# A change to a kernel

A Trainium2 kernel in raw Bass. Each change is traced through the code before it is run; then its result is given, and at the end why.

## The inputs

From the reference program:

~~~python
kernel_name = 'mk_vit_tower_d1_tok_img256_r4_ca8fe8'
~~~

The reference program's inputs, by name, type and shape:

~~~text
x: float32 [16, 1, 224, 224]
L0_tok_W: float32 [64, 64]
L0_tok_b: float32 [64]
L0_attn_Wk: float32 [64, 64]
L0_attn_Wq: float32 [64, 64]
L0_attn_Wv: float32 [64, 64]
L0_attn_Wlr: float32 [64, 1]
L0_attn_blr: float32 [1]
L0_attn_Ws: float32 [2, 64, 64]
L0_attn_bs: float32 [2, 64]
L0_ffn_ln1_w: float32 [64]
L0_ffn_ln2_w: float32 [64]
L0_ffn_wq: float32 [64, 64]
L0_ffn_wk: float32 [32, 64]
L0_ffn_wv: float32 [32, 64]
L0_ffn_wo: float32 [64, 64]
L0_ffn_router_w: float32 [8, 64]
L0_ffn_w1: float32 [8, 170, 64]
L0_ffn_w2: float32 [8, 64, 170]
L0_ffn_w3: float32 [8, 170, 64]
~~~

## The kernel

This version passes the check below. Parts that the changes do not touch are left out, as marked.

~~~python
from contextlib import ExitStack
import numpy as np
import concourse.bass as bass
from concourse import mybir
F32 = mybir.dt.float32
F32R = mybir.dt.float32r
BF16 = mybir.dt.bfloat16
ALU = mybir.AluOpType
ACT = mybir.ActivationFunctionType
AX = mybir.AxisListType
IMAGES = 16
SIDE = 28
TOK = SIDE * SIDE
TP = 112
NT = TOK // TP
D = 64
PATCH = 8
NH, NKV, HD = 4, 2, 16
QK = (NH + NKV) * HD
# ... lines 20 to 30 left out
Q_ROWS = 96
# ... lines 32 to 37 left out
C_FOLD = C_DEN + 128
C_LOW64 = C_FOLD + 64
C_LOW32 = C_LOW64 + 1
C_MAXROW = C_LOW32 + 1
C_RANK = C_MAXROW + NH
C_HALF = C_RANK + NT * NE
C_ALL = C_HALF + NT
def shape_constants():
# ... lines 46 to 48 left out
    for out in range(3):
        for r in range(128):
            part, d = (r % 64) // 16, r % 16
            src = (out * 2 + r // 64) * HD + d
# ... lines 53 to 59 left out
    for r in range(128):
        c[32 * (r // 32) + HD, C_DEN + r // 32] = 1
    c[:, C_FOLD:C_FOLD + 64] = np.concatenate([np.eye(64), np.eye(64)])
    c[64:, C_LOW64] = -1
    c[32:64, C_LOW32] = -1
    for h in range(NH):
# ... lines 66 to 68 left out
    inv = 1.0 / 10000.0 ** (np.arange(0, HD, 2, dtype=np.float32) / HD)
    freqs = np.outer(np.arange(TOK, dtype=np.float32), inv)
    emb = np.concatenate([freqs, freqs], -1)
    sign = np.where(np.arange(HD) < HD // 2, -1, 1).astype(np.float32)
    cos = np.tile(np.cos(emb).T, (NH + NKV, 1))
    sin = np.tile((np.sin(emb) * sign).T, (NH + NKV, 1))
# ... lines 75 to 80 left out
        self.bank = bank
class Steps:
    def __init__(self, eng, sem):
        self.eng, self.sem, self.start, self.n, self.base = eng, sem, 0, 0, 0
    def round(self, i, per):
        self.n, self.base = 0, self.start + i * per
    def link(self, ins):
        self.n += 1
        ins.then_inc(self.sem, 1)
        self.eng.wait_ge(self.sem, self.base + self.n)
def vit_block(nc, A):
    ctx = ExitStack()
    with ctx:
# ... lines 94 to 98 left out
        rope = sb("rope", [QK, 2, TOK])
        sel = sb("sel", [128, 6, 128], F32R)
# ... lines 101 to 112 left out
        NA = 2 * QK + NKV * HD
# ... lines 114 to 124 left out
        wo = sb("wo", [128, D])
        hx_store = nc.dram_tensor("hx_store", (TP, IMAGES, 2 * NT * D), F32, kind="Internal").ap()
        gacc = sb("gacc", [D + 1, 2, D])
        gtmp = sb("gtmp", [D + 1, 2, D])
        pv = sb("pv", [128, TOK])
        patch = pv[0:D + 1, :]
# ... lines 131 to 144 left out
        h2_held, x2_held = sb("h2_held", [TP, NT, D]), sb("x2_held", [TP, NT, D])
        rest = sb("rest", [TP, NT, D])
        sq2 = sb("sq2", [TP, NT, D])
        st2 = sb("st2", [TP, 8, NT])
        xd2 = sb("xd2", [TP, NT, 2, D])
        xd = sb("xd", [TP, NT, 2, D])
        xh = sb("xh", [128, TOK], F32R)
        xs = sb("xs", [128, TOK], F32R)
        xm = sb("xm", [128, TOK], F32R)
        xmh = sb("xmh", [128, TOK], F32R)
        qk = sb("qk", [QK, TOK])
        qkh = sb("qkh", [QK, TOK], F32R)
        qkl = sb("qkl", [QK, TOK], F32R)
        qx = sb("qx", [Q_ROWS, NH, TOK], F32R)
        kx = sb("kx", [Q_ROWS, NKV, TOK], F32R)
        v1 = sb("v1", [TP, NT, NKV, 32])
        mx = sb("mx", [TP, NT, 32])
        pt = sb("pt", [128, 2, NH, TOK])
        mraw = pt[:].rearrange("p a h n -> p (a h n)")[:, 0:2 * PAIRS * PAIR_W]
        rden = sb("rden", [TP, NT, NH])
        ke2 = sb("ke2", [TP, NT, D + 2])
        yn = sb("yn", [128, TOK])
        qk_sin = yn[0:QK, :]
        rt = sb("rt", [TP, 8, NT, NE])
        wt = sb("wt", [TP, NT, 40])
        wth = xmh[0:40, :]
# ... lines 171 to 181 left out
        for s in range(2):
            hid = [hh[0:TP, k // 3, k % 3, :].rearrange("p (t f) -> p t f", f=D) for k in range(6)]
            IM.append(Image(
                patch=(patch, yn[0:D + 1, :])[s], hx_row=(hx_row, hx_b)[s],
                h=(h_in, hx_b[:, 0:NT * D].rearrange("p (t f) -> p t f", f=D))[s],
                x1=(x1, hx_b[:, NT * D:].rearrange("p (t f) -> p t f", f=D))[s],
                xt=(xt[:], cols(xd))[s], at=(at[:], cols(xd2))[s],
# ... lines 189 to 191 left out
                dz=(dz[:], rows(su, 1))[s], dz1=(dz1[:], rows(bw, 0))[s], st=(st, st2)[s], bank=4 * s))
        P = ctx.enter_context(nc.psum_tensor("P", [128, 8, BANK], F32))
        flat = P[:, :, :].rearrange("p b n -> p (b n)")
        def tiles(b):
            return P[0:TP, b, 0:NT * D].rearrange("p (t f) -> p t f", f=D)
        def tok_cols(c):
            t0, t1 = CHUNKS[c]
            return slice(t0 * TP, t1 * TP)
# ... lines 200 to 208 stand in the diff
                next(stages[which], None)
# ... lines 210 to 244 stand in the diff
            sig1 keys_saved alr_ready si1_ready slope1_ready a1_ready values_read z2_ps sig2 si2_ready
            slope2_ready dz2_ready da_ps dz1_ready grad_ps dve_steps grads_summed pool_steps""".split()
        S1 = [{n: sem(f"{n}_{s}") for n in in_first} for s in range(2)]
        def first_pass(eng, image):
# ... lines 249 to 255 stand in the diff
                             (wk_t[:], A["wk_t"]), (wq_t[:], A["wq_t"]), (w1l_t[:], A["w1l_t"]), (ws[:], A["ws"]),
                             (wproj[:, 64:193], A["wproj"]), (wqproj[:, D:], A["wqp"]),
                             (araw[0:64, :], A["attnw"]), (araw[64:128, :], A["attnw"]),
# ... lines 259 to 261 left out
                             (w2[:], A["w2"]), (wo[:], A["wo"])):
                sp.dma_start(dst, src).then_inc(S["loaded"], 16)
            with sp.Fori(0, IMAGES // 2) as r:
# ... lines 265 to 272 left out
            for s in range(2):
                sp.wait_ge(S1[s]["hx_stored"], 16 * (IMAGES // 2) + 16)
# ... lines 275 to 279 left out
            def result_out(i):
                sp.wait_ge(S["out_ready"], i + 2)
# ... lines 282 to 284 left out
            with sp.Fori(0, IMAGES - 3) as i:
                result_out(i)
                hx_in(i + 3)
            for i in range(IMAGES - 3, IMAGES):
                result_out(i)
            sp.wait_ge(S["out_sent"], 16 * IMAGES + 16)
        N_LOADS = 19
        @block.gpsimd
        def _(pool):
            setting = Steps(pool, S["pool_set"])
            settings = [(v1[:], 0.0), (mx[:], 0.0), (wt[:], 0.0), (gacc[:], 0.0),
                        (kx[64:96, :, :].bitcast(F32), 1.0), (wproj[:, 193:194], 0.0),
                        (v1[:, :, :, HD:HD + 1], 1.0)]
# ... lines 298 to 305 left out
            def image(r, s):
# ... lines 307 to 310 left out
                for layer, (given, out, done) in enumerate((("si1_ready", m.sp1, "slope1_ready"),
# ... lines 312 to 314 left out
                    nc.gpsimd.tensor_tensor(out, m.si, m.sg, ALU.mult).then_inc(S["pool_steps"], 1)
                    nc.gpsimd.tensor_tensor(m.sq, m.si, m.sg, ALU.add).then_inc(S["pool_steps"], 1)
# ... lines 317 to 324 left out
            def memory(i):
# ... lines 326 to 330 left out
            def prepare(i):
                pool.wait_ge(S["xd_ps"], 2 * i + 1)
                pool.sem_inc(S["waited"], 1)
                nc.gpsimd.memset(qx[64:96, :, :].bitcast(F32), 0.0).then_inc(S["qx_zero"], 1)
                pool.wait_ge(S["qx_zero"], i + 1)
                yield
            def maxima(i):
                yield
            def scores(i):
                for n, (kb, q0, q1) in enumerate(PIECES):
                    if q0 == kb * TP:
                        for hp in range(2):
                            pool.wait_ge(S["exp_done"], i * 22 + 2 * n + hp + 1)
                            pool.sem_inc(S["waited"], 1)
                            d = pt[0:TP, kb % 2, 2 * hp:2 * hp + 2, kb * TP:(kb + 1) * TP]
                            nc.gpsimd.affine_select(out=d, in_=d, compare_op=ALU.is_ge, fill=0.0, base=0,
                                                    pattern=[[0, 2], [1, TP]], channel_multiplier=-1
# ... lines 348 to 361 stand in the diff
                        if p == 0:
                            pool.sem_inc(S["waited"], 1)
                            ins = nc.gpsimd.tensor_copy(zacc[:, cols], zz[:, g % 2, 0:w])
                        else:
                            ins = nc.gpsimd.tensor_tensor(zacc[:, cols], zacc[:, cols], zz[:, g % 2, 0:w], ALU.add)
                        ins.then_inc(S["z_added"], 1)
                        pool.wait_ge(S["z_added"], 8 * j + g + 1)
                    yield
            second_pass(pool, memory, prepare, maxima, scores, after, experts)
        @block.tensor
        def _(pe):
            mm = nc.tensor.matmul
            def transposes(src, rows, b, ready):
                pe.sem_inc(S["waited"], 1)
                for c, (t0, t1) in enumerate(CHUNKS):
                    for t in range(t0, t1):
                        last = nc.tensor.transpose(P[0:rows, b + c, (t - t0) * TP:(t - t0 + 1) * TP],
                                                   src(t), ident[0:TP, 0:TP])
                    last.then_inc(ready, 1)
            pe.wait_ge(S["loaded"], 16 * N_LOADS)
            pe.wait_ge(S["set_done"], 1)
            mm(P[0:D, 0, 0:D], wk_t[:], ws[0:D, 0, :], start=True, stop=True).then_inc(S["wz0_ps"], 1)
            pe.wait_ge(S["wproj_ready"], 1)
            def tiled(b, lhs, rhs, ready):
                for t in range(NT):
                    last = mm(P[0:TP, b, t * D:(t + 1) * D], lhs(t), rhs, start=True, stop=True)
                last.then_inc(ready, 1)
            def image(r, s):
# ... lines 390 to 394 left out
                tiled(b, lambda t: m.patch[:, tile(t)], tokw[:], S["h_ps"])
# ... lines 396 to 400 left out
                for t in range(NT):
                    o = b * BANK + t * 256
                    last = mm(flat[0:TP, o:o + 194], m.xt[:, tile(t)], wproj[:], start=True, stop=True)
# ... lines 404 to 409 left out
                tiled(b + 2, lambda t: m.at[:, tile(t)], ws[:, 1, :], S["z2_ps"])
# ... lines 411 to 413 left out
                for t in range(NT):
                    mm(P[0:D + 1, b + 3, 256 + D:256 + 2 * D], m.a1[:, t, 0:D + 1], m.dz[:, t, :],
# ... lines 416 to 418 left out
                tiled(b + 2, lambda t: m.xt[0:D, tile(t)], w1l_t[:], S["da_ps"])
# ... lines 420 to 422 left out
                for t in range(NT):
                    last = mm(P[0:D + 1, b + 3, 256:256 + D], m.ke[:, t, 0:D + 1], m.dz1[:, t, :],
# ... lines 425 to 429 left out
            mm(P[0:D, 0, 0:D], wq_t[:], nws[0:D, 0, :], start=True, stop=True).then_inc(S["wz_ps"], 1)
# ... lines 431 to 433 left out
            def turned(src):
                return lambda t: src[:, t, :, :].rearrange("p a f -> p (a f)")
            def memory(i):
# ... lines 437 to 440 left out
                for t in range(NT):
                    last = mm(flat[0:TP, 4 * BANK + t * 128:4 * BANK + t * 128 + 128], xt[:, t * TP:(t + 1) * TP],
# ... lines 443 to 449 left out
                tiled(4, lambda t: at[:, t * TP:(t + 1) * TP], nws[:, 1, :], S["pre_ps"])
                yield
                pe.wait_ge(S["z2_used"], i + 1)
# ... lines 453 to 490 stand in the diff
                    for h in range(NH):
                        n = qt * NH + h
                        o = (n % 2) * BANK if qt < 4 else 0
                        if n >= 2:
                            pe.wait_ge(S["smax_read"], 28 * i + n - (1 if qt < 4 else 0))
                        keys = (qt + 1) * TP
                        for k0 in range(0, keys, BANK):
                            k1 = min(keys, k0 + BANK)
                            diag = max(k0, qt * TP)
                            mm(flat[0:TP, o + k0:o + k1], qx[:, h, qt * TP:keys], kx[:, h // 2, k0:k1],
                               start=True, stop=diag >= k1)
                            if diag < k1:
# ... lines 503 to 509 stand in the diff
                    for t in range(t0, t1):
                        last = mm(P[64:96, c, (t - t0) * TP:(t - t0 + 1) * TP], mx[:, t, :], ident[0:TP, 0:TP],
                                  start=True, stop=True)
# ... lines 513 to 515 left out
                def weights(n):
                    kb, q0, q1 = PIECES[n]
                    for hp in range(2):
# ... lines 519 to 521 left out
                        for j in range(2):
                            last = mm(P[0:TP, (m % 2) * 2 + j, 0:q1 - q0], kx[:, hp, kb * TP:(kb + 1) * TP],
                                      qx[:, 2 * hp + j, q0:q1], start=True, stop=True)
                        last.then_inc(S["st_ps"], 1)
                def values(n):
# ... lines 527 to 530 left out
                    c = q0 >= 448
                    for h in range(NH):
                        last = mm(P[32 * h:32 * h + 32, 6 + c, q0 - 448 * c:q1 - 448 * c], v1[:, kb, h // 2, :],
                                  pt[0:TP, kb % 2, h, q0:q1], start=(kb == 0), stop=(kb == (6 if c else 3)))
                    last.then_inc(S["pv_ps"], 1)
                weights(0)
                pe.wait_ge(S["out_ready"], i + 1)
                yield
                for n in range(1, len(PIECES) + 1):
                    if n < len(PIECES):
                        weights(n)
                    values(n - 1)
                    yield
# ... lines 544 to 564 stand in the diff
                    c, p, k = n // 12, n // 3 % 4, n % 3
                    m = TAIL_W if k == 2 else MAIN
                    for b, ready, freed in ((2, "h1_ps", "silu_done"), (4, "h3_ps", "hh_ready")):
# ... lines 568 to 570 left out
                        for w in (wmh, wml):
                            last = mm(P[0:m, b + n % 2, 0:width(c)], w[:, o:o + m], xm[:, tok_cols(c)],
                                      start=(w is wmh), stop=(w is wml))
                        last.then_inc(S[ready], 1)
                def down(g):
                    c, p = g // 4, g % 4
                    w = width(c)
                    if g >= 1:
                        pe.wait_ge(S["bw_saved"], 8 * j + g)
                    mm(P[:, 7, 0:w], selp[:, p, :], wts[:, tok_cols(c)], start=True,
# ... lines 581 to 584 left out
                    for e in range(2):
                        mm(P[64 * e:64 * e + 64, 6, 0:w], w2[:, 3 * p + e, :], hh[:, g % 2, e, 0:w], start=True,
                           stop=False)
                    for e in range(2):
# ... lines 589 to 608 stand in the diff
                pe.wait_ge(S["z_added"], 8 * j + 8)
                for t in range(NT):
                    last = mm(P[0:TP, 6, t * D:(t + 1) * D], zacc[:, t * TP:(t + 1) * TP],
# ... lines 612 to 614 left out
            second_pass(pe, memory, prepare, maxima, scores, after, experts)
        @block.scalar
        def _(act):
            copy = lambda out, in_: nc.scalar.activation(out, in_, ACT.Copy)
            def evacuate(dst, rows, b, ps, ready, i, per, n):
                for c in range(2):
                    act.wait_ge(S[ps], i * per + n + c)
                    copy(dst[0:rows, tok_cols(c)], P[0:rows, b + c, 0:width(c)]).then_inc(S[ready], 1)
            act.wait_ge(S["set_done"], 1)
            def image(r, s):
                m, S = IM[s], S1[s]
                b = m.bank
                def evacuate(dst, n):
                    for c in range(2):
                        act.wait_ge(S["xt_ps"], 6 * r + n + c)
                        copy(dst[0:D, tok_cols(c)], P[0:D, b + c, 0:width(c)]).then_inc(S["xt_ready"], 1)
                act.wait_ge(S["h_ps"], r + 1)
                act.wait_ge(S["hx_stored"], 16 * r + 16)
                copy(m.h, tiles(b)).then_inc(S["h_saved"], 1)
                yield
                evacuate(m.xt, 1)
# ... lines 636 to 642 left out
                evacuate(m.at, 3)
# ... lines 644 to 646 left out
                nc.scalar.activation(m.sg, tiles(b + 2), ACT.Sigmoid).then_inc(S["sig2"], 1)
                yield
                evacuate(m.xt, 5)
                yield
            first_pass(act, image)
            def memory(i):
                evacuate(xt, D, 4, "pre_ps", "ar_ready", i, 6, 1)
# ... lines 654 to 656 left out
                nc.scalar.activation(sg[:], zq[:, :, 0:D], ACT.Tanh, scale=0.5).then_inc(S["tanh_z"], 1)
                yield
                evacuate(at, D, 4, "pre_ps", "ar_ready", i, 6, 4)
                yield
                act.wait_ge(S["pre_ps"], 6 * i + 6)
                nc.scalar.activation(sg[:], tiles(4), ACT.Tanh, scale=0.5).then_inc(S["tanh_z2"], 1)
                yield
# ... lines 664 to 682 stand in the diff
                act.wait_ge(S["mxt_ps"], 2 * i + 1)
                for h in range(NH):
                    nc.scalar.activation(qx[64:96, h, tok_cols(0)], P[64:96, 0, 0:width(0)], ACT.Copy,
                                         scale=con[64:96, C_MAXROW + h:C_MAXROW + h + 1]
                                         ).then_inc(S["mrow_act"], 1)
                for n, (kb, q0, q1) in enumerate(PIECES):
                    if kb >= 2:
                        act.wait_ge(S["pv_ps"], 11 * i + first_piece(kb - 1))
                    for hp in range(2):
                        m = 2 * n + hp
                        act.wait_ge(S["st_ps"], 22 * i + m + 1)
                        b = (m % 2) * 2
                        nc.scalar.activation(pt[0:TP, kb % 2, 2 * hp:2 * hp + 2, q0:q1],
# ... lines 696 to 714 stand in the diff
                        act.wait_ge(S["h1_ps"], 24 * j + n + 1)
                        if n >= 2:
# ... lines 717 to 725 stand in the diff
                        if g >= 2:
                            act.wait_ge(S["z_ready"], 8 * j + g - 1)
                        copy(bw[:, g % 2, 0:w], P[:, 7, 0:w]).then_inc(S["bw_saved"], 1)
                    yield
            second_pass(act, memory, prepare, maxima, scores, after, experts)
        @block.vector
        def _(dve):
# ... lines 733 to 737 left out
            def mean_rstd(src, centre, var, rstd, n, link, st=st, sq=sq[:], xc=xc[:]):
                if centre:
                    link(V.reduce_sum(st[:, 0, :], src, axis=AX.X))
                    link(V.tensor_scalar(st[:, 1, :], st[:, 0, :], 1.0 / D, None, ALU.mult))
                    link(V.tensor_tensor(xc, src, over_tiles(st[:, 1, :]), ALU.subtract))
                    src = xc
                link(V.tensor_tensor(sq, src, src, ALU.mult))
                link(V.reduce_sum(st[:, 5, :], sq, axis=AX.X))
                V.tensor_scalar(st[:, 2, :], st[:, 5, :], 1.0 / D, EPS_LN if centre else EPS_RMS, ALU.mult,
                                ALU.add).then_inc(var, 1)
# ... lines 748 to 750 left out
            V.tensor_copy(sel[:], con[:, C_SELH:C_SELH + 768].rearrange("p (o r) -> p o r", o=6))
# ... lines 752 to 754 left out
            for raw, hi, lo, ln in ((araw, wah, wal, 0), (rraw, wrh, wrl, 1), (mraw, wmh, wml, 1)):
                link(V.tensor_scalar(raw[:], raw[:], lnw[:, ln:ln + 1], None, ALU.mult))
# ... lines 757 to 767 left out
            dve.sem_inc(S["out_ready"], 1)
            chains = [Steps(dve, S1[s]["dve_steps"]) for s in range(2)]
            def image(r, s):
                m, S = IM[s], S1[s]
                chains[s].round(r, D1)
# ... lines 773 to 776 left out
                V.tensor_tensor(m.x1, m.xc, over_tiles(m.st[:, 3, :]), ALU.mult).then_inc(S["x1_ready"], 1)
# ... lines 778 to 781 left out
                V.tensor_tensor(m.si, pr[:, :, 0:D], m.sg, ALU.mult).then_inc(S["si1_ready"], 1)
                dve.wait_ge(S["si1_ready"], r + 1)
                V.tensor_tensor(m.a1[:, :, 0:D], m.ke[:, :, 0:D], m.si, ALU.add).then_inc(S["a1_ready"], 1)
# ... lines 785 to 787 left out
                link(V.tensor_scalar(m.st[:, 6, :], m.st[:, 4, :], MAX_ALR * 2.0 / D, None, ALU.mult))
# ... lines 789 to 791 left out
                V.tensor_tensor(m.si, tiles(b + 2), m.sg, ALU.mult).then_inc(S["si2_ready"], 1)
                dve.wait_ge(S["si2_ready"], r + 1)
                link(V.tensor_tensor(m.xc, m.xc, m.si, ALU.add))
                link(V.tensor_tensor(m.dp, m.xc, over_tiles(m.st[:, 6, :]), ALU.mult))
                dve.wait_ge(S["slope2_ready"], r + 1)
                V.tensor_tensor(m.dz, m.dp, m.sp2, ALU.mult).then_inc(S["dz2_ready"], 1)
# ... lines 798 to 800 left out
                link(V.tensor_tensor(m.xc, tiles(b + 2), m.dp, ALU.add))
                V.tensor_tensor(m.dz1, m.xc, m.sp1, ALU.mult).then_inc(S["dz1_ready"], 1)
                yield
                dve.wait_ge(S["grad_ps"], r + 1)
                V.tensor_tensor(gacc[:], gacc[:], P[0:D + 1, b + 3, 256:256 + 2 * D].rearrange(
                    "p (l n) -> p l n", l=2), ALU.add).then_inc(S["grads_summed"], 1)
                dve.wait_ge(S["grads_summed"], r + 2)
                assert chains[s].n == D1, chains[s].n
                yield
            first_pass(dve, image)
            link(V.tensor_scalar(gtmp[:], gacc[:], -1.0, None, ALU.mult))
            link(V.tensor_tensor(gtmp[:], gacc[:], gtmp[:], ALU.max))
            link(V.tensor_scalar(gtmp[:], gtmp[:], EPS_ADAM, None, ALU.add))
            link(V.reciprocal(gtmp[:], gtmp[:]))
            link(V.tensor_tensor(gtmp[:], gacc[:], gtmp[:], ALU.mult))
            link(V.tensor_scalar(gtmp[:], gtmp[:], LR, None, ALU.mult))
            link(V.tensor_scalar(nws[:], ws[:], 1.0 - LR * WD, None, ALU.mult))
# ... lines 818 to 823 left out
            def normed(src, i, link, stats, squares, var, rstd, count, dup, ready):
                mean_rstd(src, False, S[var], S[rstd], count, link, stats, squares)
                V.tensor_tensor(dup[:], src.unsqueeze(2).broadcast_to([TP, NT, 2, D]),
                                stats[:, 3, :].unsqueeze(2).unsqueeze(3).broadcast_to([TP, NT, 2, D]),
                                ALU.mult).then_inc(S[ready], 1)
            def low_parts(dst, high, low, b, given, ready, i):
                r = dst.shape[0]
                for c in range(2):
                    dve.wait_ge(S[given], 2 * i + c + 1)
                    V.scalar_tensor_tensor(dst[:, tok_cols(c)], high[:, tok_cols(c)].bitcast(F32),
                                           con[0:r, low:low + 1], P[0:r, b + c, 0:width(c)], ALU.mult,
                                           ALU.add).then_inc(S[ready], 1)
            pre = Steps(dve, S["pre_steps"])
            post = Steps(dve, S["post_steps"])
            route = Steps(dve, S["route_steps"])
            def memory(i):
                pre.round(i, D_MEMORY)
                yield
                zq = flat[0:TP, 4 * BANK:4 * BANK + NT * 128].rearrange("p (t f) -> p t f", f=128)
                dve.wait_ge(S["tanh_z"], i + 1)
                pre.link(V.scalar_tensor_tensor(sq[:], sg[:], 1.0, zq[:, :, 0:D], ALU.add, ALU.mult))
                V.scalar_tensor_tensor(a1[:, :, 0:D], sq[:], 0.5, zq[:, :, D:], ALU.mult,
                                       ALU.add).then_inc(S["a1_used"], 1)
                dve.wait_ge(S["a1_used"], i + 1)
                pre.link(V.tensor_tensor(h2[:], a1[:, :, 0:D], h_in, ALU.add))
# ... lines 849 to 851 left out
                dve.wait_ge(S["tanh_z2"], i + 1)
                V.scalar_tensor_tensor(sq[:], sg[:], 1.0, tiles(4), ALU.add, ALU.mult).then_inc(S["z2_used"], 1)
                dve.wait_ge(S["z2_used"], i + 1)
                pre.link(V.scalar_tensor_tensor(h2[:], sq[:], 0.5, h2[:], ALU.mult, ALU.add))
                yield
                mean_rstd(h2[:], True, S["var_pre"], S["rstd_pre"], 2 * i + 1, pre.link)
                pre.link(V.tensor_tensor(x2[:], xc[:], over_tiles(st[:, 3, :]), ALU.mult))
                normed(x2[:], i, pre.link, st, sq[:], "var_pre", "rstd_pre", 2 * i + 2, xd, "xd_ready")
                assert pre.n == D_MEMORY, pre.n
                yield
            def prepare(i):
                low_parts(xs, xh, C_LOW64, 0, "xh_ready", "xs_ready", i)
# ... lines 864 to 883 stand in the diff
                        n = qt * NH + h
                        dve.wait_ge(S["smax_ps"], 28 * i + n + 1)
# ... lines 886 to 892 stand in the diff
                dve.wait_ge(S["held"], i + 1)
                dve.wait_ge(S["mxt_ps"], 2 * i + 2)
                for h in range(NH):
                    V.tensor_scalar(qx[64:96, h, tok_cols(1)], P[64:96, 1, 0:width(1)],
                                    con[64:96, C_MAXROW + h:C_MAXROW + h + 1], None,
                                    ALU.mult).then_inc(S["mrow_dve"], 1)
                yield
            rank = con[0:TP, C_RANK:C_RANK + NT * NE].rearrange("p (t e) -> p t e", e=NE)
            def after(i):
# ... lines 902 to 924 stand in the diff
                dve.wait_ge(S["logit_ps"], i + 1)
                lg = P[0:TP, 7, 0:NT * NE].rearrange("p (t e) -> p t e", e=NE)
                link(V.reduce_max(st2[:, 0, :], lg, axis=AX.X))
                V.tensor_tensor(rs(0), lg, over_tiles(st2[:, 0, :], NE), ALU.subtract).then_inc(S["logit_read"], 1)
                yield
                dve.wait_ge(S["exp_r"], i + 1)
# ... lines 931 to 936 stand in the diff
                    link(V.tensor_tensor(rs(3), src, over_tiles(st2[:, 4 + k, :], NE), ALU.is_equal))
                    link(V.tensor_tensor(rs(3), rs(3), rank, ALU.mult))
                    link(V.reduce_max(st2[:, 6, :], rs(3), axis=AX.X))
                    link(V.tensor_tensor(rs(4 + k), rank, over_tiles(st2[:, 6, :], NE), ALU.is_equal))
                    if k == 0:
                        link(V.scalar_tensor_tensor(rs(2), rs(4), -2.0, rs(1), ALU.mult, ALU.add))
                        src = rs(2)
                    yield
                link(V.tensor_tensor(rs(5), rs(5), rs(4), ALU.add))
                link(V.tensor_tensor(rs(1), rs(1), rs(5), ALU.mult))
                link(V.reduce_sum(st2[:, 6, :], rs(1), axis=AX.X))
                link(V.tensor_scalar(st2[:, 6, :], st2[:, 6, :], EPS_TOP, None, ALU.add))
                link(V.reciprocal(st2[:, 6, :], st2[:, 6, :]))
                link(V.tensor_tensor(wt[:, :, 0:NE], rs(1), over_tiles(st2[:, 6, :], NE), ALU.mult))
                V.tensor_copy(wt[:, :, 32:40], wt[:, :, 0:NE]).then_inc(S["wt_ready"], 1)
                yield
                low_parts(wts, wth, C_LOW32, 6, "wth_ready", "wts_ready", i)
# ... lines 954 to 962 stand in the diff
                        g = n // 3
                        dve.wait_ge(S["silu_done"], 24 * j + n + 1)
                        dve.wait_ge(S["h3_ps"], 24 * j + n + 1)
                        if g >= 2:
                            dve.wait_ge(S["y_ps"], 8 * j + g - 1)
# ... lines 968 to 975 stand in the diff
                        if g >= 2:
                            dve.wait_ge(S["z_added"], 8 * j + g - 1)
                        V.tensor_tensor(zz[:, g % 2, 0:w], bw[:, g % 2, 0:w], P[:, 6, 0:w],
                                        ALU.mult).then_inc(S["z_ready"], 1)
                    yield
                dve.wait_ge(S["fold_ps"], j + 1)
# ... lines 982 to 988 stand in the diff
    return next(n for n, p in enumerate(PIECES) if p[0] == kb)
def lay_out(x, L0_tok_W, L0_tok_b, L0_attn_Wk, L0_attn_Wq, L0_attn_Wv, L0_attn_Wlr, L0_attn_blr, L0_attn_Ws,
# ... lines 991 to 993 left out
    patches = x.reshape(IMAGES, n, PATCH, n, PATCH).transpose(2, 4, 0, 1, 3).reshape(D, IMAGES * TOK)
# ... lines 995 to 999 left out
    half = HD // 2
    swap = (np.arange(QK) // HD) * HD + (np.arange(QK) % HD + half) % HD
# ... lines 1002 to 1015 left out
    wo = zero(128, D)
    for h in range(NH):
        wo[32 * h:32 * h + HD] = L0_ffn_wo[:, h * HD:(h + 1) * HD].T
    con, rope = shape_constants()
    out = {
        "con": con, "rope": rope, "patches": patches,
# ... lines 1022 to 1026 left out
        "w13": w13, "w2": w2, "wo": wo,
    }
    return {k: np.ascontiguousarray(v) for k, v in out.items()}
def kernel(**inputs):
# ... lines 1031 to 1035 left out
    out = nc.dram_tensor("out_tokens", (IMAGES * TOK, D), F32, kind="ExternalOutput").ap()
# ... lines 1037 to 1039 left out
    return r.results[0]["out_tokens"].reshape(IMAGES, TOK, D)
~~~

## The check

Each version is built for the chip and then run in the instruction-level simulator with its race detector on. The run must end, and the outputs must be finite and agree with the reference within bounds. A version can fail by a data race, a semaphore race, a deadlock, NaN or inf, wrong values, a read of memory that it has not written, or a refusal by the build. The simulator fills memory that was never written with NaN and refuses most reads of bytes that still belong to an earlier tile. The race detector takes semaphore waits and drains, with what follows from them, as order. Queue order serves between TensorE's matmuls and transposes, except in the row-tile case below; on another engine it does not order a compute instruction's write after an earlier compute instruction's read, whatever the distance. It also counts as data races, when nothing orders them, two engines on one PSUM bank and 32-partition quadrant, reads included; two matmuls from different row tiles of one tiling mode into one bank and quadrant; and two Pool instructions in which different Q7 cores both read or both write the same 16 partitions, the cores being counted from each operand's start partition. A wait on an engine's compute instruction covers its earlier compute instructions. Most reads of SBUF or PSUM bytes last written under another tensor's name are refused, padding included.

## Change 1, to the kernel above

~~~diff
--- before.py
+++ after.py
@@ -200,9 +200,11 @@
         def width(c):
             return (CHUNKS[c][1] - CHUNKS[c][0]) * TP
         def spread_rows(copy, o, c):
-            dst, first, b = kx if o == 2 else qx, 0 if o == 2 else 2 * o, (2 * o + c) % 4
+            dst, first, b = kx if o == 2 else qx, 0 if o == 2 else 2 * o, c
             copy(dst[0:64, first, tok_cols(c)], P[0:64, b, 0:width(c)])
             return copy(dst[0:64, first + 1, tok_cols(c)], P[64:128, b, 0:width(c)])
+        def is_image(i, which):
+            return isinstance(i, int) and i == which
         def in_turn(*stages):
             order, stages = stages[0], list(stages[1:])
             for which in order:
@@ -210,35 +212,34 @@
             for stage in stages:
                 for _ in stage:
                     pass
-        def second_pass(eng, memory, prepare, maxima, scores, after, experts):
-            experts_and_maxima = [0, 1] * 28
-            scores_and_memory = [0, 0, 1] * 6
-            after_and_prepare = [0, 1] * 4
+        def second_pass(eng, memory, prepare, maxima, scores, after, experts, sum_up=lambda i: None):
+            scores_and_memory = [0, 1, 0, 1, 0, 0, 1, 0, 0, 1, 0, 1]
+            experts_and_rest = [0, 1, 0, 1, 0, 2, 0, 1, 0, 2, 0, 1, 2, 0, 2, 0, 1, 2, 0, 2, 0, 2] + [0, 3] * 20
             def round_(i, first=False, last=False):
                 if first:
                     in_turn([], memory(i))
                     in_turn([], prepare(i))
                     in_turn([], maxima(i))
-                else:
-                    in_turn(experts_and_maxima, experts(i - 1), maxima(i))
+                before = iter(()) if first else experts(i - 1)
                 if last:
                     in_turn([], scores(i))
-                    in_turn([], after(i))
-                    in_turn([], experts(i))
+                    in_turn(experts_and_rest, before, after(i), iter(()), iter(()))
                 else:
                     in_turn(scores_and_memory, scores(i), memory(i + 1))
-                    in_turn(after_and_prepare, after(i), prepare(i + 1))
+                    in_turn(experts_and_rest, before, after(i), prepare(i + 1), maxima(i + 1))
+                sum_up(i)
             round_(0, first=True)
             with eng.Fori(1, IMAGES - 1) as i:
                 round_(i)
             round_(IMAGES - 1, last=True)
+            in_turn([], experts(IMAGES - 1))
         names = """loaded set_done weights_split wz0_ps wproj_ready dve_steps
             nws_ready wz_ps wqproj_ready hx_back hx_free pre_ps ar_ready a1_used
             xd_ready xd_ps xh_ready xs_ready qk_ps v_saved rope_done qkh_ready qkl_ready spread_ps qx_zero
             smax_ps smax_read mxt_ps mrow_act mrow_dve st_ps exp_done diag_done pv_ps pv_saved den_ps
             yn_ready rden_ready rdent_ps wo_ps logit_ps logit_read exp_r wt_ready wt_ps wth_ready wts_ready bw_ps
             bw_saved h1_ps h3_ps hh_ready y_ps z_ready z_added fold_ps out_ready out_sent
-            pool_set waited tanh_z tanh_z2 rope_read rows_act rows_dve held post_steps pre_steps route_steps z2_used rest_ready
+            pool_set waited tanh_z tanh_z2 rope_read rows_act rows_dve held post_steps pre_steps route_steps z2_used wo_used rest_ready
             rstd_post rstd_pre silu_done var_post var_pre xd2_ps xd2_ready xm_ready xmh_ready""".split()
         S = {n: sem(n) for n in names}
         in_first = """patch_in patch_used h_ps h_saved var_ready rstd_ready x1_ready hx_stored xt_ps xt_ready proj_ps
@@ -249,7 +250,7 @@
             with eng.Fori(0, IMAGES // 2) as r:
                 in_turn([0, 1] * 9, image(r, 0), image(r, 1))
         block = ctx.enter_context(nc.Block())
-        D1, D_MEMORY, D_AFTER, D_ROUTER = 9, 11, 4, 21
+        D1, D_MEMORY, D_AFTER, D_ROUTER = 9, 11, 3, 21
         @block.sync
         def _(sp):
             for dst, src in ((con[:], A["con"]), (rope[:], A["rope"]), (tokw[:], A["tokw"]),
@@ -348,14 +349,16 @@
                                                     ).then_inc(S["diag_done"], 1)
                     yield
             def after(i):
-                yield
-                yield
+                for k in range(3):
+                    yield
                 rstd(st2, "var_post", "rstd_post", i + 1)
                 yield
             def experts(j):
-                for n in range(27):
-                    if n % 3 == 2 and n > 2:
-                        g = n // 3 - 1
+                yield
+                yield
+                for n in range(28):
+                    if n % 3 == 0 and n > 3:
+                        g = n // 3 - 2
                         c, p = g // PAIRS, g % PAIRS
                         w, cols = width(c), tok_cols(c)
                         pool.wait_ge(S["z_ready"], 8 * j + g + 1)
@@ -453,38 +456,41 @@
                 yield
             def prepare(i):
                 pe.wait_ge(S["xd_ready"], i + 1)
+                if not is_image(i, 0):
+                    pe.wait_ge(S["yn_ready"], 2 * i)
                 transposes(turned(xd), 128, 0, S["xd_ps"])
                 yield
                 pe.wait_ge(S["xs_ready"], 2 * i + 2)
+                if not is_image(i, 0):
+                    pe.wait_ge(S["wo_used"], i)
                 for c in range(2):
+                    if c == 1:
+                        pe.wait_ge(S["rope_read"], 2 * i + 1)
                     for k in range(2):
                         for w in (wah, wal):
-                            last = mm(P[0:QK, 2 - 2 * c + k, 0:width(c)], w[:, k * QK:(k + 1) * QK],
+                            last = mm(P[0:QK, k, 0:width(c)], w[:, k * QK:(k + 1) * QK],
                                       xs[:, tok_cols(c)], start=(w is wah), stop=(w is wal))
                     last.then_inc(S["qk_ps"], 1)
-                pe.wait_ge(S["rope_read"], 2 * i + 1)
+                    yield
+                pe.wait_ge(S["rope_read"], 2 * i + 2)
                 for t in range(NT):
                     for w in (wah, wal):
-                        last = mm(P[0:TP, 2, t * 32:(t + 1) * 32], xs[:, t * TP:(t + 1) * TP], w[:, 2 * QK:],
+                        last = mm(P[0:TP, 0, t * 32:(t + 1) * 32], xs[:, t * TP:(t + 1) * TP], w[:, 2 * QK:],
                                   start=(w is wah), stop=(w is wal))
                 last.then_inc(S["qk_ps"], 1)
                 yield
-                yield
                 pe.wait_ge(S["qkl_ready"], i + 1)
+                pe.wait_ge(S["v_saved"], i + 1)
                 for o in range(3):
                     for c in range(2):
-                        n = 2 * o + c
-                        if o == 2:
-                            pe.wait_ge(S["rows_act" if c == 0 else "rows_dve"], 3 * i + 1)
-                        if n == 2:
-                            pe.wait_ge(S["v_saved"], i + 1)
-                        b = n % 4
-                        mm(P[:, b, 0:width(c)], sel[0:QK, o, :], qkh[:, tok_cols(c)], start=True, stop=False)
-                        mm(P[:, b, 0:width(c)], sel[0:QK, 3 + o, :], qkl[:, tok_cols(c)], start=False,
+                        if o:
+                            pe.wait_ge(S["rows_act" if c == 0 else "rows_dve"], 3 * i + o)
+                        mm(P[:, c, 0:width(c)], sel[0:QK, o, :], qkh[:, tok_cols(c)], start=True, stop=False)
+                        mm(P[:, c, 0:width(c)], sel[0:QK, 3 + o, :], qkl[:, tok_cols(c)], start=False,
                            stop=True).then_inc(S["spread_ps"], 1)
+                    yield
                 pe.wait_ge(S["rows_act"], 3 * i + 3)
                 pe.wait_ge(S["rows_dve"], 3 * i + 3)
-                yield
             def maxima(i):
                 pe.wait_ge(S["qx_zero"], i + 1)
                 for qt in range(NT):
@@ -503,7 +509,8 @@
                                 last = mm(flat[0:TP, o + diag:o + k1], idb[:],
                                           maskb[:, diag - qt * TP:k1 - qt * TP], start=False, stop=True)
                         last.then_inc(S["smax_ps"], 1)
-                        yield
+                        if qt >= 4 or h % 2:
+                            yield
             def scores(i):
                 pe.wait_ge(S["smax_read"], 28 * i + 28)
                 for c, (t0, t1) in enumerate(CHUNKS):
@@ -544,21 +551,17 @@
             def after(i):
                 pe.wait_ge(S["pv_saved"], 2 * i + 2)
                 for t in range(NT):
-                    last = mm(P[0:TP, 4, t * NH:(t + 1) * NH], pv[:, t * TP:(t + 1) * TP],
+                    last = mm(P[0:TP, 0, t * NH:(t + 1) * NH], pv[:, t * TP:(t + 1) * TP],
                               con[:, C_DEN:C_DEN + NH], start=True, stop=True)
                 last.then_inc(S["den_ps"], 1)
+                yield
                 pe.wait_ge(S["rden_ready"], i + 1)
-                transposes(turned(xd2), 128, 4, S["rdent_ps"])
+                transposes(turned(xd2), 128, 0, S["rdent_ps"])
                 yield
                 pe.wait_ge(S["yn_ready"], 2 * i + 2)
-                for t in range(NT):
-                    last = mm(P[0:TP, 6, t * D:(t + 1) * D], yn[:, t * TP:(t + 1) * TP], wo[:], start=True,
-                              stop=True)
-                last.then_inc(S["wo_ps"], 1)
-                yield
-                yield
-                pe.wait_ge(S["xd2_ready"], i + 1)
-                transposes(turned(xd2), 128, 4, S["xd2_ps"])
+                if not is_image(i, IMAGES - 1):
+                    pe.wait_ge(S["xs_ready"], 2 * i + 4)
+                tiled(0, lambda t: yn[:, t * TP:(t + 1) * TP], wo[:], S["wo_ps"])
                 yield
             def experts(j):
                 def up(n):
@@ -589,20 +592,24 @@
                         last = mm(P[64 * e:64 * e + 64, 6, 0:w], w2[64 * e:64 * e + TAIL, 3 * p + 2, :],
                                   hh[64 * e:64 * e + TAIL, g % 2, 2, 0:w], start=False, stop=True)
                     last.then_inc(S["y_ps"], 1)
+                pe.wait_ge(S["xd2_ready"], j + 1)
+                transposes(turned(xd2), 128, 4, S["xd2_ps"])
+                yield
                 pe.wait_ge(S["xm_ready"], 2 * j + 2)
                 for t in range(NT):
                     for w in (wrh, wrl):
                         last = mm(P[0:TP, 7, t * NE:(t + 1) * NE], xm[:, t * TP:(t + 1) * TP], w[:],
                                   start=(w is wrh), stop=(w is wrl))
                 last.then_inc(S["logit_ps"], 1)
-                for n in range(26):
+                yield
+                for n in range(27):
                     if n < 24:
                         up(n)
-                    if n == 3:
+                    if n == 4:
                         pe.wait_ge(S["wt_ready"], j + 1)
                         transposes(lambda t: wt[:, t, :], 40, 6, S["wt_ps"])
-                    if n % 3 == 1 and n > 1:
-                        if n == 4:
+                    if n % 3 == 2 and n > 2:
+                        if n == 5:
                             pe.wait_ge(S["wts_ready"], 2 * j + 2)
                         down(n // 3 - 1)
                     yield
@@ -664,19 +671,20 @@
             def prepare(i):
                 evacuate(xh, 128, 0, "xd_ps", "xh_ready", i, 2, 1)
                 yield
+                yield
+                yield
                 act.wait_ge(S["qk_ps"], 3 * i + 3)
-                v = P[0:TP, 2, 0:NT * 32].rearrange("p (t g d) -> p t g d", g=NKV, d=HD)
+                v = P[0:TP, 0, 0:NT * 32].rearrange("p (t g d) -> p t g d", g=NKV, d=HD)
                 for g in range(NKV):
                     last = copy(v1[:, :, g, 0:HD], v[:, :, g, :])
                 last.then_inc(S["v_saved"], 1)
-                yield
                 act.wait_ge(S["rope_done"], i + 1)
                 copy(qkh[:], qk[:]).then_inc(S["qkh_ready"], 1)
                 yield
                 for o in range(3):
                     act.wait_ge(S["spread_ps"], 6 * i + 2 * o + 1)
                     spread_rows(copy, o, 0).then_inc(S["rows_act"], 1)
-                yield
+                    yield
             def maxima(i):
                 yield
             def scores(i):
@@ -696,19 +704,18 @@
                                              P[0:TP, b:b + 2, 0:q1 - q0], ACT.Exp,
                                              scale=float(HD) ** -0.5).then_inc(S["exp_done"], 1)
                     yield
-            def after(i):
                 act.wait_ge(S["pv_ps"], 11 * i + 11)
                 for c in range(2):
                     copy(pv[:, tok_cols(c)], P[:, 6 + c, 0:width(c)]).then_inc(S["pv_saved"], 1)
-                yield
-                yield
-                yield
-                evacuate(xmh, 128, 4, "xd2_ps", "xmh_ready", i, 2, 1)
+            def after(i):
                 yield
             def experts(j):
+                evacuate(xmh, 128, 4, "xd2_ps", "xmh_ready", j, 2, 1)
+                yield
                 act.wait_ge(S["logit_read"], j + 1)
                 nc.scalar.activation(rt[:, 1, :, :], rt[:, 0, :, :], ACT.Exp).then_inc(S["exp_r"], 1)
-                for n in range(26):
+                yield
+                for n in range(27):
                     if n < 24:
                         w = width(n // 12)
                         r = TAIL_W if n % 3 == 2 else MAIN
@@ -717,9 +724,9 @@
                             act.wait_ge(S["hh_ready"], 24 * j + n - 1)
                         nc.scalar.activation(su[0:r, n % 2, 0:w], P[0:r, 2 + n % 2, 0:w],
                                              ACT.Silu).then_inc(S["silu_done"], 1)
-                    if n == 3:
+                    if n == 4:
                         evacuate(wth, 40, 6, "wt_ps", "wth_ready", j, 2, 1)
-                    if n % 3 == 1 and n > 1:
+                    if n % 3 == 2 and n > 2:
                         g = n // 3 - 1
                         w = width(g // 4)
                         act.wait_ge(S["bw_ps"], 8 * j + g + 1)
@@ -864,20 +871,19 @@
                 yield
                 for c in range(2):
                     dve.wait_ge(S["qk_ps"], 3 * i + c + 1)
-                    b = 2 - 2 * c
-                    V.tensor_tensor(qk[:, tok_cols(c)], P[0:QK, b, 0:width(c)], rope[:, 0, tok_cols(c)], ALU.mult)
-                    V.tensor_tensor(qk_sin[:, tok_cols(c)], P[0:QK, b + 1, 0:width(c)], rope[:, 1, tok_cols(c)],
+                    V.tensor_tensor(qk[:, tok_cols(c)], P[0:QK, 0, 0:width(c)], rope[:, 0, tok_cols(c)], ALU.mult)
+                    V.tensor_tensor(qk_sin[:, tok_cols(c)], P[0:QK, 1, 0:width(c)], rope[:, 1, tok_cols(c)],
                                     ALU.mult).then_inc(S["rope_read"], 1)
+                    yield
                 dve.wait_ge(S["rope_read"], 2 * i + 2)
                 V.tensor_tensor(qk[:], qk[:], qk_sin[:], ALU.add).then_inc(S["rope_done"], 1)
-                yield
                 dve.wait_ge(S["qkh_ready"], i + 1)
                 V.tensor_tensor(qkl[:], qk[:], qkh[:].bitcast(F32), ALU.subtract).then_inc(S["qkl_ready"], 1)
                 yield
                 for o in range(3):
                     dve.wait_ge(S["spread_ps"], 6 * i + 2 * o + 2)
                     spread_rows(V.tensor_copy, o, 1).then_inc(S["rows_dve"], 1)
-                yield
+                    yield
             def maxima(i):
                 for qt in range(NT):
                     for h in range(NH):
@@ -886,7 +892,8 @@
                         o = (n % 2) * BANK if qt < 4 else 0
                         V.reduce_max(mx[:, qt, h:h + 1], flat[0:TP, o:o + (qt + 1) * TP],
                                      axis=AX.X).then_inc(S["smax_read"], 1)
-                        yield
+                        if qt >= 4 or h % 2:
+                            yield
             def scores(i):
                 V.tensor_copy(h2_held[:], h2[:])
                 V.tensor_copy(x2_held[:], x2[:]).then_inc(S["held"], 1)
@@ -902,23 +909,25 @@
                 post.round(i, D_AFTER)
                 link = post.link
                 dve.wait_ge(S["den_ps"], i + 1)
-                link(V.reciprocal(rden[:], P[0:TP, 4, 0:NT * NH].rearrange("p (t h) -> p t h", h=NH)))
+                link(V.reciprocal(rden[:], P[0:TP, 0, 0:NT * NH].rearrange("p (t h) -> p t h", h=NH)))
                 V.tensor_copy(xd2[:].rearrange("p t a (b n) -> p t (a b) n", n=32),
                               rden[:].unsqueeze(3).broadcast_to([TP, NT, NH, 32])).then_inc(S["rden_ready"], 1)
+                yield
                 for c in range(2):
                     dve.wait_ge(S["rdent_ps"], 2 * i + c + 1)
-                    V.tensor_tensor(yn[:, tok_cols(c)], pv[:, tok_cols(c)], P[:, 4 + c, 0:width(c)],
+                    V.tensor_tensor(yn[:, tok_cols(c)], pv[:, tok_cols(c)], P[:, c, 0:width(c)],
                                     ALU.mult).then_inc(S["yn_ready"], 1)
                 yield
                 dve.wait_ge(S["wo_ps"], i + 1)
-                link(V.tensor_tensor(x2_held[:], x2_held[:], tiles(6), ALU.add))
+                V.tensor_tensor(x2_held[:], x2_held[:], tiles(0), ALU.add).then_inc(S["wo_used"], 1)
+                dve.wait_ge(S["wo_used"], i + 1)
+                yield
+                normed(x2_held[:], i, link, st2, sq2[:], "var_post", "rstd_post", i + 1, xd2, "xd2_ready")
+                assert post.n == D_AFTER, post.n
+                yield
+            def sum_up(i):
                 V.tensor_tensor(rest[:], h2_held[:], x2_held[:], ALU.add).then_inc(S["rest_ready"], 1)
-                yield
-                normed(x2_held[:], i, link, st2, sq2[:], "var_post", "rstd_post", i + 1, xd2, "xd2_ready")
-                yield
-                low_parts(xm, xmh, C_LOW64, 4, "xmh_ready", "xm_ready", i)
-                yield
-                assert post.n == D_AFTER, post.n
+                dve.wait_ge(S["rest_ready"], i + 1)
             def router(i):
                 route.round(i, D_ROUTER)
                 link = route.link
@@ -931,6 +940,7 @@
                 link(V.reduce_sum(st2[:, 1, :], rs(1), axis=AX.X))
                 link(V.reciprocal(st2[:, 1, :], st2[:, 1, :]))
                 link(V.tensor_tensor(rs(1), rs(1), over_tiles(st2[:, 1, :], NE), ALU.mult))
+                yield
                 src = rs(1)
                 for k in range(2):
                     link(V.reduce_max(st2[:, 4 + k, :], src, axis=AX.X))
@@ -954,9 +964,12 @@
                 assert route.n == D_ROUTER, route.n
                 yield
             def experts(j):
+                low_parts(xm, xmh, C_LOW64, 4, "xmh_ready", "xm_ready", j)
+                yield
                 routing = router(j)
                 next(routing)
-                for n in range(27):
+                yield
+                for n in range(28):
                     if n < 24:
                         w = width(n // 12)
                         r = TAIL_W if n % 3 == 2 else MAIN
@@ -968,8 +981,8 @@
                         V.tensor_tensor(hh[0:r, g % 2, n % 3, 0:w], su[0:r, n % 2, 0:w],
                                         P[0:r, 4 + n % 2, 0:w], ALU.mult).then_inc(S["hh_ready"], 1)
                     next(routing, None)
-                    if n % 3 == 2 and n > 2:
-                        g = n // 3 - 1
+                    if n % 3 == 0 and n > 3:
+                        g = n // 3 - 2
                         w = width(g // 4)
                         dve.wait_ge(S["y_ps"], 8 * j + g + 1)
                         dve.wait_ge(S["bw_saved"], 8 * j + g + 1)
@@ -982,7 +995,7 @@
                 dve.wait_ge(S["out_sent"], j * 16 + 16)
                 V.tensor_tensor(res[:], rest[:], tiles(6), ALU.add).then_inc(S["out_ready"], 1)
                 yield
-            second_pass(dve, memory, prepare, maxima, scores, after, experts)
+            second_pass(dve, memory, prepare, maxima, scores, after, experts, sum_up)
 PIECES = [(kb, q0, q1) for kb in range(NT)
           for q0, q1 in (((kb * TP, 448), (448, TOK)) if kb < 4 else ((kb * TP, TOK),))]
 def first_piece(kb):
~~~

### Trace

1. Hunks in order.
 - `spread_rows`: bank becomes `c`, so banks 0 and 1; `is_image` is added.
 - `second_pass`: new orders. `experts(i - 1)` moves from before `scores(i)` to after it, interleaved with `after(i)`, `prepare(i + 1)`, `maxima(i + 1)`. `sum_up` is added, and a trailing `experts(IMAGES - 1)`.
 - Semaphore `wo_used` added; `D_AFTER` 4 to 3.
 - Pool: `after` yields three times before `rstd`; `experts` starts with two yields and its `zz` step moves by one.
 - PE `prepare`: banks 0 and 1 only, new waits on `yn_ready`, `wo_used`, `rope_read`, `v_saved`, `rows_*`. `maxima`: fewer yields. `after`: bank 0 for den and wo, 0 and 1 for rdent. `experts`: takes the `xd2` transposes (banks 4, 5), body shifted by one.
 - ACT: `v` from bank 0; the `pv` copy moves into `scores`, the `xmh` evacuation into `experts`.
 - DVE: matching banks and yields; `rest` moves to `sum_up`, `low_parts(xm...)` to `experts`.

2. Does `spread_rows` on two banks race? PE writes bank `c` for o=1 only after `rows_act` (c=0) or `rows_dve` (c=1) reaches `3 * i + o`. ACT increments on its second copy for bank 0, DVE likewise for bank 1. For image 1, o=1 needs 4, and image 0 left 3, so the wait means that o=0 was copied. The first spread into bank 0 follows `v_saved >= i + 1`, and bank 1 was read before `rope_done`, which precedes `qkl_ready`. Closed by these waits.

3. Does the wo_used/xs_ready exchange lock up in round 0? The 0 entries are empty there, so every engine takes after, after, prepare, after, prepare, after, prepare and so on. PE: den; rdent; xd transposes, with `yn_ready >= 2 * 1`, which DVE gives in its second `after` step; wo, with `xs_ready >= 4`. DVE's first `prepare(1)` step gives that from ACT's `xh`, before DVE waits for `wo_ps`. Then qk with `wo_used >= 1`, given in DVE's third `after` step. The chain moves forward, and `wo` into bank 0 follows the reads of `P[0:128, 0]` by ACT and DVE.

4. Is `qk_sin`, a view of `yn`, written while `wo` still reads it? DVE writes it after `qk_ps`, whose matmuls follow the wo matmuls on PE. The Trainium skill states on its TensorE page that MATMULs start and complete in program order, so the semaphore covers wo. `yn` is safe there.

5. Does `assert post.n == D_AFTER` hold? Links in DVE `after`: the reciprocal, one. `normed` without centring links the square and the reduce_sum, two more. The x2_held add is no longer a link. That makes 3, the new constant. The variance `tensor_scalar` uses its own semaphore.

6. `maxima` on banks 0 and 1: for qt=0, n=0 uses bank 0 and n=1 bank 1; for qt≥4, o=0 and keys up to 784 cover both. From n=2 PE waits for `smax_read`, at n=16 for 28i+16-0, since `qt < 4` is false. All earlier reads are then done. For n=0 and 1 the banks were freed by `rows_act` and `rows_dve` at 3i+3. Experts use banks 2 to 7, so the overlap is disjoint in banks.

7. Which waits assumed that `experts(i - 1)` precedes `scores(i)`? PE `scores` is unchanged between the hunks at 503 and 544: `weights(0)`, then `pe.wait_ge(S["out_ready"], i + 1)`, then `yield`. The increments of `out_ready`: DVE adds 1 at setup (`dve.sem_inc(S["out_ready"], 1)`), and each `experts(j)` adds 1 on its closing `V.tensor_tensor(res[:], rest[:], tiles(6), ALU.add)`. So value j+2 means experts j has finished. The sync engine agrees: `result_out(i)` waits for `i + 2`, so no other setup increment can be hidden without sending result 0 early.

8. Run the new rounds. Round 0: `before = iter(())`. PE `scores(0)` asks for 1, which setup gave. Then `after(0)`, `prepare(1)`, `maxima(1)`, `sum_up(0)`. No experts run, so `out_ready` stays at 1.
 Round 1, the first Fori trip, i=1: `in_turn(scores_and_memory, scores(i), memory(i + 1))` comes first. The leading 0 makes PE issue `weights(0)` and then wait for `out_ready >= 2`. The only source is the `res` add in DVE `experts(0)`.

9. Can DVE reach that add while PE waits? It needs `fold_ps >= 1`, `y_ps`, `h3_ps` and `logit_ps`, all produced in PE `experts(0)`. On PE that generator, created as `before`, is first advanced in `in_turn(experts_and_rest, before, after(i), ...)`, after all of `scores(1)`. DVE also stands earlier: its own `scores(1)` must finish first. PE's wait is in its instruction stream, so nothing behind it is issued.
 A middle trip, i=7, asks for 8 where experts 0 to 5 could have given at most 7; i=15 asks for 16 with at most 15. The count is short by one in every round after 0. No removed line lowers it, and no hunk touches this wait.

10. Could something else fail earlier? In round 0, `rest` is written once after `x2_held` is ordered by `wo_used`, and `sum_up` waits for itself. `pv` is copied by ACT at the end of `scores` after the last `pv_ps`, and den into bank 0 waits for `pv_saved`, which follows ACT's exps. The `qx` memset by Pool waits for `xd_ps`, behind all PE reads in `scores(0)`. The unprinted memory lines cannot be judged. No earlier race is visible.

11. Weighing: the bank moves and the new exchanges close on their waits. The `out_ready` wait in PE `scores(1)` needs an increment that lies behind it on the same queue, on every schedule. The forecast is a hang in round 1: PE, DVE, ACT and the output queue stop with `out_ready` at 1.

Verdict before the run: it deadlocks (chance of passing: 3 in 100).

### Result

The version failed with a data race.

~~~text
PsumBankConflict: PSUM bank conflict (core 0): Activation READ(P) and the earlier PE WRITE(P) both use PSUM bank 0, partitions 0-31, and nothing orders them: the earlier instruction is PE instruction #1338 and engine Activation is only synchronized with PE instructions through #1334.
Prior Instruction I-1164 :  PE Matmult out=[dt.float32@P_set:[[4096, 112], [1, 112]]] in=[dt.bfloat16@maskb_set:[[112, 112], [1, 112]], dt.bfloat16@idb_set:[[112, 112], [1, 112]]] start_tensor_calc=False stop_tensor_calc=True tile_size=(128, 128) tile_position=(0, 0)  update:S[smax_ps]++1
Current Instruction I-2936 : ACT Activation wait:S[spread_ps]>=11 out=[dt.float32r@kx_set:[[1568, 64], [1, 448]]] in=[dt.float32@P_set:[[4096, 64], [1, 448]], 0, 1, 0] func=ActivationFunctionType.Copy 
~~~

## Trying a fix

The ACT read waits for `spread_ps` >= 11 = 6 * 1 + 2 * 2 + 1: `prepare(1)`, o=2, bank 0. The PE write adds the `idb`/`maskb` product of `maxima` and updates `smax_ps`. ACT is synchronized through PE #1334; the write is #1338. `experts_and_rest` has seven 2 entries. PE `prepare` now yields seven times (1 + 2 + 1 + 3), so the `rows_act` and `rows_dve` waits behind its last yield come in an eighth step, which the leftover loop runs only after the twenty 3 entries have issued `maxima(1)`. Step 6 took those waits as earlier. The two waits belong at the head of `maxima`, their user, independent of turn counts. Steps 7 to 9 found a second slip: PE `scores(i)` needs `out_ready` from `experts(i - 1)`, now behind it. Setup plus experts 0 to i - 2 give i.

~~~diff
--- before.py
+++ after.py
@@ -490,7 +490,7 @@
                            stop=True).then_inc(S["spread_ps"], 1)
                     yield
+            def maxima(i):
                 pe.wait_ge(S["rows_act"], 3 * i + 3)
                 pe.wait_ge(S["rows_dve"], 3 * i + 3)
-            def maxima(i):
                 pe.wait_ge(S["qx_zero"], i + 1)
                 for qt in range(NT):
@@ -542,5 +542,5 @@
                     last.then_inc(S["pv_ps"], 1)
                 weights(0)
-                pe.wait_ge(S["out_ready"], i + 1)
+                pe.wait_ge(S["out_ready"], 1 if is_image(i, 0) else i)
                 yield
                 for n in range(1, len(PIECES) + 1):
~~~

Every `maxima` matmul now follows both engines' last spread copies, which they issue in the same seventh turn, so no cycle arises. The `out_ready` wait still orders the bank 6 read of experts i - 2 before `values`, and its increment precedes it on every queue. `hx_in(i + 3)` follows result i, early enough for `memory(i + 3)`. Left-out waits in `scores`, `memory` and `up` could still assume the old order, which is the main risk. Chance of passing: 72 in 100.

The patched version failed with a data race.

~~~text
RaceCondition: Single-core race (core 0)
WRITE(rest) without proper synchronization with prior op READ(rest) which is DVE instruction #578, but this WRITE is only synchronized with DVE instructions through #576.
Prior Instruction I-4547 : DVE TensorTensor wait:S[out_sent]>=R[DVE_tmp_4544] out=[dt.float32@dz_set:[[448, 112], [1, 448]]] in=[dt.float32@rest_set:[[448, 112], [1, 448]], dt.float32@P_set+3072:[[4096, 112], [1, 448]]] op=AluOpType.add  update:S[out_ready]++1
Current Instruction I-4548 : DVE TensorTensor out=[dt.float32@rest_set:[[448, 112], [1, 448]]] in=[dt.float32@h2_held_set:[[448, 112], [1, 448]], dt.float32@x2_held_set:[[448, 112], [1, 448]]] op=AluOpType.add  update:S[rest_ready]++1
~~~

### A second try, on top of the first

The first faults are gone: the run passes `maxima(1)` and the `out_ready` wait and reaches `rest`, a fault they hid. The earlier READ(`rest`), DVE #578, is the `res` add closing `experts`; it updates `out_ready`. The current WRITE(`rest`) is the add in `sum_up`, synchronized with DVE only through #576. After the add, `in_turn` finishes the round and `sum_up(i)` overwrites `rest` at once, with no wait for the add. The change moved this write out of `after` to directly behind `experts(i - 1)`. DVE queue order does not order a write after an earlier read. The repair makes DVE wait for that `out_ready` increment: setup gives 1 and experts 0 to i - 1 give i, so i + 1. In `sum_up`, the wait covers every round with one line.

~~~diff
--- before.py
+++ after.py
@@ -927,4 +927,5 @@
                 yield
             def sum_up(i):
+                dve.wait_ge(S["out_ready"], i + 1)
                 V.tensor_tensor(rest[:], h2_held[:], x2_held[:], ALU.add).then_inc(S["rest_ready"], 1)
                 dve.wait_ge(S["rest_ready"], i + 1)
~~~

The wait holds the `rest` write until the `res` add is complete. It cannot lock up: in round 0 setup already gave 1, and later the awaited increment comes from an instruction earlier on the same queue, 16 in the last round. The count is exact, since `experts(i)` follows `sum_up(i)`. `h2_held` and `x2_held` are rewritten only after `rest_ready`. A further hidden fault in later rounds or in left-out lines remains possible. Chance of passing: 80 in 100.

The patched version passed the check.

The run confirms the three edits together in the simulator; the patched version was not run on a chip, and no run tested the `out_ready` count in `scores` alone. The patch cures the faults. It keeps the two-bank layout and the interleaving, and gives up the overlap of the first maxima with the last spread copies and of the `rest` write with the `res` add before it. For the left-out lines only the passing run speaks. The `rest` edit meets the check's rule for a write after an earlier read; no run showed that a chip would overwrite `rest` too early without it. In the first try, "its increment precedes it on every queue" is loose: the increment is made on DVE's queue alone, by `experts(i - 2)`, all of whose work is issued before `scores(i)` on each engine.

## Why change 1 failed

The deciding rule for the first fault is order per PSUM bank and quadrant, from the check and the Trainium skill's PSUM page. By that page a chip is harmed: an overlap raises `PSUM_COLLISION`, and colliding reads mostly get wrong data. By the code, the matmul may also overwrite values not yet read. Before the change, spread and maxima were in separate `in_turn` calls, and the waits stood before the last `yield` of PE `prepare`, so they were emitted first.

For `out_ready`, PE's wait stands ahead, on PE's queue, of the `experts(i - 1)` matmuls that DVE's increment needs, so it cannot end. Before the change `experts(i - 1)` ran ahead of `scores(i)`.

For `rest`, the check's rule decides: outside TensorE, queue order does not order a compute instruction's write after an earlier compute instruction's read. Before the change `rest` was written in `after(i)`, behind `scores(i)` and its chain of waits on PE, which held `out_ready` at `i + 1`.

The trace in hindsight. Step 6 went wrong: "the banks were freed by `rows_act` and `rows_dve` at 3i+3". It took those waits to precede the maxima because they stand above them in the source. Counting the yields of PE `prepare` against the 2s in the order list would have shown the tail left for the leftover loop. Step 11's "the bank moves and the new exchanges close on their waits" falls with it as to the bank moves, and the run ended in a race in round 0 before the forecast hang. The waits of step 2 order the spreads among themselves; they do not cover the o=2 reads against the maxima.

Steps 7 to 9 name a separate fault that the code supports. It lies in round 1, after the first race, so no run showed it. Step 11 words it wrongly as "an increment that lies behind it on the same queue": the increment is DVE's, and what lies behind the wait on PE's queue is the work it needs, as step 9 says. The patched version asks for 1 in image 0 and for `i` afterwards.

Step 10 cleared `rest` from round 0 alone, where no `experts` had read it. In later rounds `sum_up(i)` follows the `res` add of `experts(i - 1)`, and its own wait comes after the write. "No earlier race is visible" missed the bank race in round 0 as well.

To carry over. When generator stages are interleaved by an order list, count each stage's yields against its entries: a wait after the last yield may be emitted behind the next stage's instructions, so a wait that guards a reused buffer or PSUM bank must be emitted before the first access that needs it. When a stage moves, recheck every wait and every buffer write that relied on its old place.
